# A change to a kernel

A Trainium2 kernel in raw Bass. Each change is traced through the code before it is run; then its result is given, and at the end why.

## The inputs

From the reference program:

~~~python
kernel_name = 'mk_conv_seq_d2_conv_nchw192_r2_9e36c9'
~~~

The reference program's inputs, by name, type and shape:

~~~text
x: float32 [8, 96, 64, 64]
L0_conv_plk_filter: float32 [96, 1, 17, 17]
L0_conv_bn1_gamma: float32 [96]
L0_conv_bn1_beta: float32 [96]
L0_conv_bn1_mean: float32 [96]
L0_conv_bn1_var: float32 [96]
L0_conv_pw_weight: float32 [96, 96]
L0_conv_bn2_gamma: float32 [96]
L0_conv_bn2_beta: float32 [96]
L0_conv_bn2_mean: float32 [96]
L0_conv_bn2_var: float32 [96]
L0_conv_se_w1: float32 [32, 96]
L0_conv_se_b1: float32 [32]
L0_conv_se_w2: float32 [96, 32]
L0_conv_se_b2: float32 [96]
L0_conv_gamma: float32 [1]
L1_conv_ln_g: float32 [96]
L1_conv_ln_b: float32 [96]
L1_conv_W_in: float32 [96, 384]
L1_conv_conv_w: float32 [192, 4]
L1_conv_conv_b: float32 [192]
L1_conv_W_xproj: float32 [192, 38]
L1_conv_W_dt: float32 [6, 192]
L1_conv_b_dt: float32 [192]
L1_conv_A_log: float32 [192, 16]
L1_conv_D: float32 [192]
L1_conv_W_out: float32 [192, 96]
~~~

## The kernel

This version passes the check below. Parts that the changes do not touch are left out, as marked.

~~~python
from contextlib import ExitStack
from functools import partial
import concourse.bass as bass
from concourse import mybir
F32 = mybir.dt.float32
BF16 = mybir.dt.bfloat16
ALU = mybir.AluOpType
ACT = mybir.ActivationFunctionType
AX_X = mybir.AxisListType.X
P = 128
B, C, H, W = 8, 96, 64, 64
L = H * W
BN_EPS = 1e-5
LN_EPS = 1e-5
K = 17
PAD = K // 2
XH = W // 2
SHIFTS = PAD + 1
NEAR = PAD // 2
XP = XH + 2 * NEAR
CB = 4
BATCHES = C // CB
FCOLS = SHIFTS * 2
FROWS = 2 * K
YG = 4
NYG = H // YG
DI = 192
HALF = DI // 2
DS = 16
DR = 6
DCONV = 4
T = 1024
SL = 512
NS = L // SL
CHUNKS = L // T
HALO = DCONV - 1
XN = T + 2 * HALO
GC = P // DS
UNITS = DI // GC
HU = UNITS // 2
QN = 32 // GC
ITERS = B * CHUNKS
# ... lines 43 to 47 left out
def wait(eng, sem, count, when=True):
    if when is True or not isinstance(when, (bool, int)) or when:
        eng.wait_ge(sem, count)
def over_slices(eng, *stages):
    most = max(lead for lead, _ in stages)
    def image(b, last=False):
        for s in range(NS):
            for lead, what in stages:
                if s + lead < NS:
                    what(b, s + lead)
                elif not last:
                    what(b + 1, s + lead - NS)
    for s in range(most):
        for lead, what in stages:
            if s >= most - lead:
                what(0, s - (most - lead))
    image(0)
# ... lines 65 to 70 stand in the diff
def load_exp_ln(nc):
    nc.scalar.add_instruction(mybir.InstLoadActFuncSet(name=nc.get_next_instruction_name(), act_func_set_id=EXP_LN, ins=[], outs=[]))
def convolution(nc, d, hs):
    with ExitStack() as ctx:
        def sb(name, shape, dt=F32):
            return ctx.enter_context(nc.sbuf_tensor(name, shape, dt))
        def sem(name):
            return ctx.enter_context(nc.semaphore(name))
# ... lines 79 to 92 left out
        pw = [ctx.enter_context(nc.psum_tensor(f"pw{i}", [P, SL], F32)) for i in range(2)]
# ... lines 94 to 109 left out
        after = [range(NYG // CB * i, NYG // CB * (i + 1)) for i in range(CB)]
# ... lines 111 to 239 left out
def pointwise(nc, d, hs, gate):
    with ExitStack() as ctx:
        def sb(name, shape, dt=F32):
            return ctx.enter_context(nc.sbuf_tensor(name, shape, dt))
        def sem(name):
            return ctx.enter_context(nc.semaphore(name))
        HID = 32
        GROUPS = B * XH // 4
        GPB = GROUPS // B
# ... lines 249 to 259 left out
        sums = sb("sums", [C, GROUPS])
# ... lines 261 to 279 left out
        loads = [(ident[:, :], d["ident"]), (wpw[:, :], d["pw_t"]), (se1[:, :], d["se_w1_t"]), (se2[:, :], d["se_w2_t"]),
                 (b1[:, :], d["se_b1"].unsqueeze(1)), (b2[:, :], d["se_b2"].unsqueeze(1)),
                 (gam[:, :], d["gamma"].partition_broadcast(C))]
# ... lines 283 to 355 left out
def normalise(nc, d, gate):
    RING = 8
    NM = 4
    with ExitStack() as ctx:
        def sb(name, shape, dt=F32):
            return ctx.enter_context(nc.sbuf_tensor(name, shape, dt))
        def sem(name):
            return ctx.enter_context(nc.semaphore(name))
# ... lines 364 to 381 left out
        stored = [sem(f"ln_stored{i}") for i in range(RING)]
# ... lines 383 to 402 left out
                def load(b, s):
                    r = s % RING
                    after(sp, added, NS * b + s - RING + 1)
                    sp.dma_start(h_in[:, r, :], d["act_scr"][b, :, s * SL:(s + 1) * SL]).then_inc(loaded[r], 16)
                    sp.dma_start(x_in[:, r, :], d["x_tok"][b, :, s * SL:(s + 1) * SL]).then_inc(loaded[r], 16)
# ... lines 408 to 416 left out
                def add(b, s):
                    r = s % RING
                    dve.wait_ge(loaded[r], 32 * (NS // RING * b + s // RING + 1))
                    after(dve, mean_ready, NS * b + s - RING + 1)
                    nc.vector.scalar_tensor_tensor(x1[:, r, :], h_in[:, r, :], gate[:, bass.ds(b, 1)], x_in[:, r, :],
                                                   ALU.mult, ALU.add).then_inc(added, 1)
# ... lines 423 to 462 left out
                def store(b, s):
                    act.wait_ge(affine, NS * b + s + 1)
                    act.dma_start(xn[b, :, HALO + s * SL:HALO + (s + 1) * SL], xo[:, s % RING, :]).then_inc(stored[s % RING], 16)
# ... lines 466 to 475 left out
def tap_rows():
    pieces = []
    for tap in range(DCONV):
        lo = 0
        while lo < C:
# ... lines 481 to 483 left out
            lo = hi
# ... lines 485 to 487 left out
def weights(nc, d, w):
    with ExitStack() as ctx:
        def sb(name, shape, dt=F32):
            return ctx.enter_context(nc.sbuf_tensor(name, shape, dt))
        def sem(name):
            return ctx.enter_context(nc.semaphore(name))
        w_in = sb("w_in", [P, 3, DI])
        taps = sb("taps", [P, 3, DI])
        wx = sb("wx", [P, 2, DR + 2 * DS])
        states = sb("states", [3 * DS, DS])
        vectors = sb("vectors", [P, 3, 2, 2])
        skip = sb("skip", [P, 2])
        a_log = sb("a_log", [P, QN, UNITS])
        ident = sb("ident_w", [P, DI])
        w_loaded = sem("w_loaded")
# ... lines 503 to 505 left out
        loads = []
        for tap, lo, hi, j, at in tap_rows():
            rows = slice(at, at + hi - lo)
            loads.append((w_in[rows, j, :], d["w_in"][lo:hi, 0:DI]))
            loads.append((taps[rows, j, :], d["conv_taps"][tap * DI:(tap + 1) * DI].partition_broadcast(hi - lo)))
# ... lines 511 to 519 stand in the diff
        for k in range(QN):
            rows = slice(32 * k, 32 * k + 32)
            loads.append((w["gather"][rows, :], d["gather"].rearrange("(g s) n -> g s n", s=DS)[:, 0:4, 32 * k:32 * k + 32]))
            for q in range(QN):
                loads.append((a_log[rows, q, :], d["a_log"].rearrange("(g s) n -> g s n", s=DS)[:, 4 * q:4 * q + 4, :]))
        with nc.Block() as block:
            @block.sync
            def _(sp):
                for dst, src in loads[0::2]:
                    sp.dma_start(dst, src).then_inc(w_loaded, 16)
            @block.scalar
            def _(act):
                for dst, src in loads[1::2]:
                    act.dma_start(dst, src).then_inc(w_loaded, 16)
                act.wait_ge(w_loaded, 16 * len(loads))
                for k in range(QN):
                    rows = slice(32 * k, 32 * k + 32)
                    nc.scalar.activation(w["a"][rows, :].rearrange("p (m q) -> p q m", q=QN),
                                         a_log[rows, :, :].rearrange("p q (m k) -> p q m k", k=QN)[:, :, :, k], ACT.Exp).then_inc(a_exp, 1)
                act.wait_ge(a_exp, QN)
                nc.scalar.mul(w["a"][:, :], w["a"][:, :], -1.0)
            @block.vector
            def _(dve):
                nc.vector.memset(w["low"][:, :, :], 0.0).then_inc(low_zero, 1)
                dve.wait_ge(w_loaded, 16 * len(loads))
                nc.vector.tensor_tensor(w["conv"][:, :, :], w_in[:, :, :], taps[:, :, :], ALU.mult)
                for q in range(QN):
                    nc.vector.tensor_copy(w["spread"][:, q, :].rearrange("p (c s) -> p c s", s=4),
                                          states[:, 4 * q:4 * q + 4].unsqueeze(1).broadcast_to([3 * DS, 32, 4]))
                dve.wait_ge(low_zero, 1)
                nc.vector.tensor_copy(w["low"][:, :, 0:DR], wx[:, :, 0:DR])
                nc.vector.tensor_copy(w["low"][:, :, 32:64], wx[:, :, DR:])
                for k, to in enumerate((w["conv_b"], w["dt_b"], skip)):
                    for col, at, h, lo, hi in channel_rows():
                        rows = slice(at, at + hi - lo)
                        last = nc.vector.tensor_copy(to[rows, col:col + 1], vectors[rows, k, col, h:h + 1])
                last.then_inc(skip_ready, 1)
                dve.wait_ge(skip_ready, 1)
                nc.vector.tensor_scalar(w["skip"][:, 0:P], ident[:, 0:P], skip[:, 0:1], None, ALU.mult)
                nc.vector.tensor_scalar(w["skip"][:, P:DI], ident[:, P:DI], skip[:, 1:2], None, ALU.mult)
def scan(nc, d, w):
    with ExitStack() as ctx:
        def sb(name, shape, dt=F32):
            return ctx.enter_context(nc.sbuf_tensor(name, shape, dt))
        def sem(name):
            return ctx.enter_context(nc.semaphore(name))
# ... lines 566 to 571 left out
        NDA, NSLOT, NHR, NHC = 4, 3, 4, 6
# ... lines 573 to 582 left out
        ends = sb("ends", [P, 3, UNITS])
# ... lines 584 to 586 left out
        low = sb("low", [P, SL])
        y_sb = sb("y_sb", [P, SL])
        soft = sb("soft", [P, T + SL])
# ... lines 590 to 595 stand in the diff
        zeroed = sem("zeroed")
        b_spread = sem("b_spread")
        decay_ready = sem("decay_ready")
# ... lines 599 to 602 left out
        carried = sem("carried")
# ... lines 604 to 606 left out
        y_stored = sem("y_stored")
        xn_in = sem("xn_in")
        prep_done = sem("prep_done")
        prep_out = sem("prep_out")
# ... lines 611 to 620 left out
        b_in = {q: sem(f"b_in{q}") for q in POOL_QUADS}
        dt_stored = pair("dt_stored")
# ... lines 623 to 628 stand in the diff
        PART = (slice(0, SL), slice(SL, T), slice(T, T + SL))
        HALVES = (slice(0, T), slice(T, T + SL))
# ... lines 631 to 637 stand in the diff
        XN_AT = 2
        BC_AT, B_RAW_AT, B_SPLIT_STORE_AT, STACK_AT = 4, 7, 12, 15
        B_AT = tuple(11 + i for i in range(len(POOL_QUADS)))
        C_AT = (16, 18, 20, 22)
        DT_STORE_AT = (7, 13)
# ... lines 643 to 648 stand in the diff
        def by_dve(n):
            return sum(1 for m in range(n) if m not in BY_POOL)
# ... lines 651 to 661 left out
        def earlier(lag, u, n, it, dr):
            if isinstance(u, int) and u < lag:
# ... lines 664 to 666 left out
            return u - lag, n - lag + UNITS, it - (1 - dr), 1 - dr
        def later(lead, u, n, it, dr):
# ... lines 669 to 685 stand in the diff
                        n = m + LEAD
                        where = (n, it, dr) if n < UNITS else (n - UNITS, it + dr, 1 - dr)
                        for kind, what in tasks:
                            if kind == "front":
                                what(UNITS * p + n, *where)
# ... lines 691 to 702 stand in the diff
                def ready(*counts):
                    return [c if isinstance(c, int) else sp.snap(sp.to_reg(c)) for c in counts]
                def tokens(it, dr):
                    return it % CHUNKS * T if dr == 0 else it % CHUNKS * -T + (CHUNKS - 1) * T
                def rows_by_four(scr, g):
                    return scr[g, :, :, :].rearrange("c b t -> c (b t)").unsqueeze(1).broadcast_to([32, 4, 2 * T])
                def load_dt(u, n, it, dr):
                    pn = 2 * it + dr
                    stored, free = ready(16 * 4 * (pn + 1), u - 8)
# ... lines 712 to 718 left out
                def load_u(u, n, it, dr):
# ... lines 720 to 726 left out
                    if n == 16:
                        sp.wait_ge(u_stored[1], stored)
                    wait(sp, drive_ready, dve_free, not first)
                    wait(sp, pool_drive, pool_free, not first)
                    r, _ = place(n, dr)
                    sp.dma_start(u_rep[r][:, :, :].rearrange("p b t -> p (b t)"), rows_by_four(d["u_scr"][dr], n // 8)).then_inc(u_in[r], 16)
                def front(u, n, it, dr):
                    if isinstance(u, int) and u == 0:
                        load_dt(0, 0, it, dr)
                        load_u(0, 0, it, dr)
                    if n % 8 == 0:
# ... lines 738 to 752 stand in the diff
                        sp.wait_ge(prep_out, out)
                        for s in range(2):
                            sp.dma_start(bc[:, s * SL:(s + 1) * SL], low[64 * s + 32:64 * s + 64, :]).then_inc(bc_stored, 16)
                    if m == B_RAW_AT:
                        stored, free = ready(32 * (pn + 1), 16 * pn)
                        sp.wait_ge(bc_stored, stored)
                        wait(sp, b_split_stored, free, pn)
                        sp.dma_start(b3[:, 0, :], bc[0:DS, :].rearrange("s (g c) -> (s g) c", c=P)).then_inc(b_raw_in, 16)
                    if m == B_SPLIT_STORE_AT:
                        made, = ready(2 * (pn + 1))
# ... lines 763 to 780 left out
                    for h in range(2):
# ... lines 782 to 792 left out
                        if m == U_STORE_AT[h]:
# ... lines 794 to 797 left out
                            for j in range(4):
# ... lines 799 to 801 left out
                                else:
                                    steps = slice(j // 2 * SL, j // 2 * SL + SL)
                                    sp.dma_start(d["u_scr"][dr][2, :, j % 2, steps], u_sb[rows, T:]).then_inc(u_stored[h], 16)
                def back(m, p, it, dr):
                    if m in Y_STORE_AT:
                        g = Y_STORE_AT.index(m)
                        made, = ready(NG * p + g + 1)
                        sp.wait_ge(y_ready, made)
                        for b in range(2):
                            for i in range(2):
                                at = 32 * (2 * b + i)
# ... lines 813 to 821 stand in the diff
                for q in range(QN):
                    sp.wait_ge(c_in[q], 16 * (LAST + 1))
                for q in POOL_QUADS:
                    sp.wait_ge(b_in[q], 16 * (LAST + 1))
                for h in range(2):
                    sp.wait_ge(dt_stored[h], 16 * 4 * (LAST + 1))
                    sp.wait_ge(u_stored[h], 16 * 4 * (LAST + 1))
# ... lines 829 to 834 left out
            def _(pe):
# ... lines 836 to 849 left out
                def back(m, p, it, dr):
# ... lines 851 to 865 left out
                    if m % 8 == SKIP_AT:
                        for b in range(2):
                            for i in range(2):
                                at = 32 * (2 * b + i)
                                if g < 2:
                                    rows, cols, steps = slice(0, P), slice(64 * g + 32 * b, 64 * g + 32 * b + 32), PART[i]
# ... lines 872 to 878 stand in the diff
                        j = CONV_AT[g].index(m)
                        if j == 0:
# ... lines 881 to 886 stand in the diff
                            for s in range(2):
                                mm = nc.tensor.matmul(prep_ps[64 * s:64 * s + 64, :], w["conv"][:, j, P:DI], xn[:, j, PART[s]],
# ... lines 889 to 898 stand in the diff
                            rows = slice(64 * s, 64 * s + 64)
                            mm = nc.tensor.matmul(prep_ps[rows, :], w["low"][rows, 1, :], xa[dr][rows, PART[2]], start=False, stop=True)
                        mm.then_inc(prep_done, 1)
                    if m in DT_AT:
                        g = DT_AT.index(m)
                        pe.wait_ge(prep_out, NPREP * pn + 4 + g)
                        if g < 2:
                            rows = slice(64 * g, 64 * g + DR)
                            mm = nc.tensor.matmul(prep_ps[:, :], w["dt"][rows, 0:P], low[rows, :], start=True, stop=True)
                        else:
                            for s in range(2):
# ... lines 910 to 916 stand in the diff
                    g, q, b = group(n)
                    by_pool_here = n in BY_POOL
                    places = NSLOT if by_pool_here else NDA
                    wait(act, scanned, u - places + 1, not isinstance(u, int) or u >= places)
                    if n == CARRY_AT:
                        act.wait_ge(kept, u - CARRY_AT)
                    r, loads = place(n, dr)
                    if n % 8 == 0:
                        act.wait_ge(dt_in[r], 16 * (NG * it + loads))
                    col = (2 * g + b) * QN + q
                    to = u_ps[n % NSLOT] if by_pool_here else decay[by_dve(n) % NDA]
                    nc.scalar.activation(to[:, :], dt_rep[r][:, b, :], ACT.Exp, scale=w["a"][:, col:col + 1]).then_inc(decay_ready, 1)
                    if n == CARRY_AT:
                        _, _, itv, drv = earlier(CARRY_AT + 1, u, n, it, dr)
                        at = drv * UNITS + (itv % CHUNKS) // (CHUNKS - 1) * ((2 - drv) * UNITS)
                        nc.scalar.copy(carry[:, drv, :], ends[:, :, :].rearrange("p d n -> p (d n)")[:, bass.ds(at, UNITS)]).then_inc(carried, 1)
# ... lines 933 to 955 stand in the diff
                        wait(act, bc_stored, 32 * pn, pn)
                        nc.scalar.copy(low[:, :], prep_ps[:, :]).then_inc(prep_out, 1)
                    if m in DT_AT:
                        g = DT_AT.index(m)
                        h = g // 2
                        if g != 1:
                            wait(act, u_ready, 2 * (pn - 1) + h + 1, pn)
                            wait(act, dt_stored[h], 64 * pn, pn)
                        act.wait_ge(prep_done, NPREP * pn + 5 + g)
                        nc.scalar.activation(soft[:, PART[g]], prep_ps[:, :], ACT.Abs, bias=w["dt_b"][:, h:h + 1])
                        nc.scalar.activation(dt_sb[:, PART[g]], prep_ps[:, :], ACT.Relu, bias=w["dt_b"][:, h:h + 1]).then_inc(prep_out, 1)
                        if g >= 1:
                            act.wait_ge(prep_out, NPREP * pn + 5 + g)
                            nc.scalar.activation(soft[:, HALVES[h]], soft[:, HALVES[h]], ACT.Exp, scale=-1.0).then_inc(soft_step, 1)
                            act.wait_ge(soft_step, 2 * (2 * pn + h) + 1)
                            nc.scalar.activation(soft[:, HALVES[h]], soft[:, HALVES[h]], ACT.Ln, bias=1.0).then_inc(soft_step, 1)
                def back(n, p, it, dr):
                    if n == 0 or n % 8:
                        return
                    g = n // 8 - 1
# ... lines 976 to 984 stand in the diff
                nc.vector.memset(carry[:, :, :], 0.0).then_inc(summed, NHC)
                nc.vector.memset(ends[:, 2, :], 0.0).then_inc(zeroed, 1)
                dve.wait_ge(zeroed, 1)
                def drive(v, nv, itv, drv):
# ... lines 989 to 992 left out
                    r, loads = place(nv, drv)
                    if nv % 8 == 0:
                        dve.wait_ge(u_in[r], 16 * (NG * itv + loads))
                    dve.wait_ge(b_spread, drives(nv, 2 * itv + drv))
                    nc.vector.tensor_tensor(slot[:, :], slot[:, :], u_rep[r][:, b, :], ALU.mult).then_inc(drive_ready, 1)
                def scan_unit(v, nv, itv, drv):
                    dve.wait_ge(decay_ready, v + 1)
# ... lines 1000 to 1006 stand in the diff
                        dve.wait_ge(pool_drive, pool_drives(nv, 2 * itv + drv))
                        factor, term = slot, drive_p[by_pool(nv) % 2]
                    else:
                        dve.wait_ge(drive_ready, drives(nv, 2 * itv + drv))
                        factor, term = decay[by_dve(nv) % NDA], slot
                    nc.vector.tensor_tensor_scan(hring[nv % NHR][:, ::step], factor[:, ::step], term[:, ::step],
                                                 carry[:, drv, nv:nv + 1], ALU.mult, ALU.add).then_inc(scanned, 1)
                def front(u, n, it, dr):
                    if (was := earlier(DRIVE_LAG, u, n, it, dr)) is not None:
# ... lines 1016 to 1022 stand in the diff
                    if nv not in BY_POOL:
                        return
                    g, q, b = group(nv)
                    r, loads = place(nv, drv)
                    k = by_pool(nv)
                    pool.wait_ge(u_in[r], 16 * (NG * itv + loads))
                    pool.wait_ge(b_in[q], 16 * (2 * itv + drv + 1))
                    was = BY_POOL[k - 2] if k >= 2 else BY_POOL[k - 2] - UNITS
                    wait(pool, scanned, v - (nv - was) + 1, not isinstance(v, int) or v >= nv - was)
                    nc.gpsimd.tensor_tensor(drive_p[k % 2][:, :], u_rep[r][:, b, :], b_rep[q][:, :], ALU.mult).then_inc(pool_drive, 1)
                def front(u, n, it, dr):
# ... lines 1034 to 1036 left out
                    v, nv, itv, drv = was
                    q = group(nv)[1]
                    if nv < 8 and nv % 2 == 0:
                        pool.wait_ge(c_in[q], 16 * (2 * itv + drv + 1))
                    pool.wait_ge(scanned, v + 1)
# ... lines 1042 to 1048 stand in the diff
                            nc.gpsimd.tensor_tensor(dt_sb[:, HALVES[h]], soft[:, HALVES[h]], dt_sb[:, HALVES[h]], ALU.add).then_inc(dt_ready, 1)
                        if m == U_AT[h]:
                            pool.wait_ge(dt_ready, 2 * pn + h + 1)
                            pool.wait_ge(silu_done, pn + 1)
                            wait(pool, u_stored[h], 64 * pn, pn)
                            nc.gpsimd.tensor_tensor(u_sb[:, HALVES[h]], dt_sb[:, HALVES[h]], xa[dr][:, HALVES[h]], ALU.mult).then_inc(u_ready, 1)
                    if m == BSPLIT_AT:
                        pool.wait_ge(b_raw_in, 16 * (pn + 1))
                        nc.gpsimd.tensor_tensor(b3[:, 1, :], b3[:, 0, :], upper(b3[:, 0, :]), ALU.subtract).then_inc(b_split, 1)
                        pool.wait_ge(b_split, 2 * pn + 1)
                        nc.gpsimd.tensor_tensor(b3[:, 2, :], b3[:, 1, :], upper(b3[:, 1, :]), ALU.subtract).then_inc(b_split, 1)
                run(pool, ("front", front), ("prep", prep))
# ... lines 1061 to 1069 stand in the diff
        w_out = sb("w_out", [HALF, 2, C])
        yf = sb("yf", [HALF, R, 2, SL])
        yb = sb("yb", [HALF, R, 2, SL])
        xz = sb("xz", [C, R, SL])
        ys = sb("ys", [HALF, R, 2, SL])
        sz = sb("sz", [HALF, R, 2, SL])
        yg = sb("yg", [HALF, R, 2, SL])
        res = sb("res", [C, R, SL])
# ... lines 1078 to 1080 left out
        o_loaded = [sem(f"o_loaded{i}") for i in range(R)]
        o_stored = [sem(f"o_stored{i}") for i in range(R)]
        y_sum = sem("y_sum")
        z_made = sem("z_made")
        z_silu = sem("z_silu")
        gated = sem("gated")
        projected = sem("projected")
        res_ready = sem("res_ready")
        with nc.Block() as block:
            @block.sync
# ... lines 1091 to 1157 stand in the diff
    return {n: ctx.enter_context(nc.sbuf_tensor("w_" + n, s, t)) for n, (s, t) in shapes.items()}
def vision_mixer_kernel(nc, d):
    d["act_scr"] = nc.dram_tensor("act_scr", [B, C, L], F32, kind="Internal").ap()
    d["xn_scr"] = nc.dram_tensor("xn_scr", [B, C, L + 2 * HALO], F32, kind="Internal").ap()
    d["y_scr"] = [nc.dram_tensor(f"y_scr{i}", [B, DI, L], F32, kind="Internal").ap() for i in range(2)]
    d["dt_scr"] = [nc.dram_tensor(f"dt_scr{i}", [DI // 64, 32, 2, T], F32, kind="Internal").ap() for i in range(2)]
# ... lines 1164 to 1166 left out
    with nc.sbuf_tensor("gate", [C, B], F32) as gate:
        with nc.sbuf_tensor("hs", [P, C * B * XH], F32) as hs:
# ... lines 1169 to 1184 left out
    cols = np.empty((2, K, C, SHIFTS, 2), np.float32)
# ... lines 1186 to 1243 left out
~~~

## The check

Each version is built for the chip and then run in the instruction-level simulator with its race detector on. The run must end, and the outputs must be finite and agree with the reference within bounds. A version can fail by a data race, a semaphore race, a deadlock, NaN or inf, wrong values, a read of memory that it has not written, or a refusal by the build. The simulator fills memory that was never written with NaN and refuses most reads of bytes that still belong to an earlier tile. The race detector takes semaphore waits and drains, with what follows from them, as order. Queue order serves between TensorE's matmuls and transposes, except in the row-tile case below; on another engine it does not order a compute instruction's write after an earlier compute instruction's read, whatever the distance. It also counts as data races, when nothing orders them, two engines on one PSUM bank and 32-partition quadrant, reads included; two matmuls from different row tiles of one tiling mode into one bank and quadrant; and two Pool instructions in which different Q7 cores both read or both write the same 16 partitions, the cores being counted from each operand's start partition. A wait on an engine's compute instruction covers its earlier compute instructions. Most reads of SBUF or PSUM bytes last written under another tensor's name are refused, padding included.

## Change 1, to the kernel above

~~~diff
--- before.py
+++ after.py
@@ -65,6 +65,12 @@
     with eng.Fori(1, B - 1) as b:
         image(b)
     image(B - 1, last=True)
+def over_last(eng, *stages):
+    most = max(lead for lead, _ in stages)
+    for s in range(-most, NS):
+        for lead, what in stages:
+            if 0 <= s + lead < NS:
+                what(s + lead)
 def after(eng, sem, count):
     if not isinstance(count, int) or count > 0:
         eng.wait_ge(sem, count)
@@ -511,9 +517,11 @@
         for col, at, h, lo, hi in channel_rows():
             rows = slice(at, at + hi - lo)
             loads.append((wx[rows, col, :], d["w_x"][lo:hi, h, :]))
+            loads.append((w["out"][rows, col, :], d["w_out"][lo:hi, h, :]))
             for k, name in enumerate(("conv_b", "dt_b", "skip")):
                 loads.append((vectors[rows, k, col, :], d[name][lo:hi, :]))
         loads += [(w["dt"][64 * s:64 * s + DR, :], d["w_dt"]) for s in range(2)]
+        loads.append((w["z"][:, :], d["w_in"][:, DI:2 * DI]))
         loads.append((ident[:, 0:P], d["ident"]))
         loads += [(ident[64 * s:64 * s + 64, P:DI], d["ident"][0:64, 0:64]) for s in range(2)]
         loads += [(states[i * DS:(i + 1) * DS, :], d["ident"][0:DS, 0:DS]) for i in range(3)]
@@ -590,6 +598,11 @@
         dt_sb = sb("dt_sb", [P, T + SL])
         u_sb = sb("u_sb", [P, T + SL])
         b3 = sb("b3", [P, 3, P])
+        y_fwd = sb("y_fwd", [P, SL + SL // 2])
+        y_bwd = sb("y_bwd", [P, SL + SL // 2])
+        z_sb = sb("z_sb", [P, SL + SL // 2])
+        xz = sb("xz", [C, SL])
+        res = sb("res", [C, SL])
         u_ps = [ctx.enter_context(nc.psum_tensor(f"u_ps{i}", [P, 2 * SL], F32)) for i in range(NSLOT)]
         y_ps = ctx.enter_context(nc.psum_tensor("y_ps", [P, SL], F32))
         prep_ps = ctx.enter_context(nc.psum_tensor("prep_ps", [P, SL], F32))
@@ -623,6 +636,15 @@
         u_stored = pair("u_stored")
         dt_in = pair("dt_in")
         u_in = pair("u_in")
+        slice_in = sem("slice_in")
+        z_made = sem("z_made")
+        z_out = sem("z_out")
+        z_silu = sem("z_silu")
+        y_sum = sem("y_sum")
+        gated = sem("gated")
+        projected = sem("projected")
+        res_ready = sem("res_ready")
+        out_stored = sem("out_stored")
         CARRY_AT = 10
         SKIP_AT = 3
         NPREP = 7
@@ -631,7 +653,7 @@
         SILU_AT = 0
         LOW_AT = 2
         DT_AT = (4, 5, 6)
-        CONV_AT = ((8, 9, 10), (12, 13, 14), (16, 17, 18))
+        CONV_AT = ((9, 10, 11), (13, 14, 15), (17, 18, 19))
         SUM_AT = (6, 11)
         U_AT = (8, 13)
         BSPLIT_AT = 10
@@ -643,6 +665,9 @@
         U_STORE_AT = (9, 15)
         TAP_ROWS = tap_rows()
         NG = UNITS // 8
+        SLICE_AT, Z_AT = 14, (21, 22)
+        SUM_Y_AT, GATE_AT, PROJECT_AT, RES_AT, OUT_STORE_AT = 1, 3, 7, 8, 10
+        SLICE_DMAS = 7
         Y_STORE_AT = tuple(8 * (g + 1) + 2 if g < NG - 1 else UNITS for g in range(NG))
         NPD = len(BY_POOL)
         NDD = UNITS - NPD
@@ -669,17 +694,20 @@
             if n + lead < UNITS:
                 return u + lead, n + lead, it, dr
             return u + lead, n + lead - UNITS, it + dr, 1 - dr
+        OUT_LAG = 2 * CHUNKS
+        def slice_of(it):
+            return it // CHUNKS - 1, (it + 1) % CHUNKS * T
         def run(eng, *tasks):
             for kind, pn in (("conv", 0), ("prep", 0), ("conv", 1)):
                 for m in range(UNITS):
                     for has, what in tasks:
                         if has == kind:
-                            what(m, pn, 0, pn)
+                            what(m, pn, 0, pn, False)
             for n in range(LEAD):
                 for kind, what in tasks:
                     if kind == "front":
                         what(n, n, 0, 0)
-            with eng.Fori(0, ITERS) as it:
+            def iteration(it, gates, slices):
                 for dr in range(2):
                     p = 2 * it + dr
                     for m in range(UNITS):
@@ -691,12 +719,21 @@
                             elif kind == "back":
                                 what(m, p, it, dr)
                             elif kind == "prep":
-                                what(m, p + 1, it + dr, 1 - dr)
-                            else:
-                                what(m, p + 2, it + 1, dr)
+                                what(m, p + 1, it + dr, 1 - dr, slices[dr])
+                            elif kind == "conv":
+                                what(m, p + 2, it + 1, dr, slices[dr])
+                            elif kind == "gate" and gates[dr]:
+                                what(m, p + 1 - OUT_LAG, it + dr, 1 - dr)
+                            elif kind == "slice" and slices[dr]:
+                                what(m, p - OUT_LAG, it, dr)
                     for kind, what in tasks:
                         if kind == "back":
                             what(UNITS, p, it, dr)
+            with eng.Fori(0, CHUNKS - 1) as it:
+                iteration(it, (False, False), (False, False))
+            iteration(CHUNKS - 1, (False, True), (False, False))
+            with eng.Fori(CHUNKS, ITERS) as it:
+                iteration(it, (True, True), (True, True))
         with nc.Block() as block:
             @block.sync
             def _(sp):
@@ -738,15 +775,15 @@
                         load_dt(*later(8, u, n, it, dr))
                     if n % 8 == 2:
                         load_u(*later(6, u, n, it, dr))
-                def conv(m, pn, it, dr):
+                def conv(m, pn, it, dr, slicing):
                     if m == XN_AT:
                         it = it if isinstance(it, int) else it % ITERS
                         wait(sp, prep_done, NPREP * (pn - 1) + 3, not isinstance(pn, int) or pn > 0)
                         for tap, lo, hi, j, at in TAP_ROWS:
                             first = tokens(it, dr) + (tap if dr == 0 else 2 * HALO - tap)
                             sp.dma_start(xn[at:at + hi - lo, j, :], d["xn_scr"][it // CHUNKS, lo:hi, bass.ds(first, T)]).then_inc(xn_in, 16)
-                def prep(m, pn, it, dr):
-                    first = isinstance(pn, int)
+                def prep(m, pn, it, dr, slicing):
+                    first = isinstance(pn, int) and pn == 0
                     bc = d["bc_scr"][dr]
                     if m == BC_AT:
                         out, = ready(NPREP * pn + 4)
@@ -813,9 +850,30 @@
                                 row = 32 * (2 * g + b)
                                 sp.dma_start(d["y_scr"][dr][it // CHUNKS, row:row + 32, bass.ds(tokens(it, dr) + i * SL, SL)],
                                              y_sb[at:at + 32, :]).then_inc(y_stored, 16)
-                run(sp, ("front", front), ("prep", prep), ("conv", conv), ("back", back))
+                def gate(m, k, it, dr):
+                    if m == SLICE_AT:
+                        image, at = slice_of(it)
+                        at = at + dr * SL
+                        made, free, stored = ready(2 * k, k, 64 * NG * (k + OUT_LAG - 1))
+                        wait(sp, z_made, made, k)
+                        wait(sp, projected, free, k)
+                        sp.wait_ge(y_stored, stored)
+                        sp.dma_start(xz[:, :], d["xn_scr"][image, :, bass.ds(at + HALO, SL)]).then_inc(slice_in, 16)
+                        for to, scr in ((y_fwd, d["y_scr"][0]), (y_bwd, d["y_scr"][1])):
+                            sp.dma_start(to[:, 0:SL], scr[image, 0:P, bass.ds(at, SL)]).then_inc(slice_in, 16)
+                            for s in range(2):
+                                sp.dma_start(to[64 * s:64 * s + 64, SL:], scr[image, P:DI, bass.ds(at + s * (SL // 2), SL // 2)]).then_inc(slice_in, 16)
+                def slice_out(m, k, it, dr):
+                    if m == OUT_STORE_AT:
+                        image, at = slice_of(it)
+                        made, = ready(k + 1)
+                        sp.wait_ge(res_ready, made)
+                        sp.dma_start(d["out"][image, :, bass.ds(at + dr * SL, SL)], res[:, :]).then_inc(out_stored, 16)
+                run(sp, ("front", front), ("prep", prep), ("conv", conv), ("back", back), ("gate", gate), ("slice", slice_out))
                 LAST = 2 * ITERS
                 sp.wait_ge(y_stored, 16 * 4 * NG * LAST)
+                sp.wait_ge(slice_in, 16 * SLICE_DMAS * (LAST - OUT_LAG + 1))
+                sp.wait_ge(out_stored, 16 * (LAST - OUT_LAG))
                 sp.wait_ge(xn_in, 96 * (LAST + 2))
                 sp.wait_ge(b_raw_in, 16 * (LAST + 1))
                 sp.wait_ge(stack_in[0], 16 * (ITERS + 1))
@@ -872,7 +930,7 @@
                                 else:
                                     rows, cols, steps = slice(64 * i, 64 * i + 64), slice(P + 32 * b, P + 32 * b + 32), PART[2]
                                 nc.tensor.matmul(y_ps[at:at + 32, :], w["skip"][rows, cols], xa[dr][rows, steps], start=False, stop=False)
-                def conv(m, pn, it, dr):
+                def conv(m, pn, it, dr, slicing):
                     for g in range(3):
                         if m not in CONV_AT[g]:
                             continue
@@ -881,6 +939,8 @@
                             if g == 0:
                                 pe.wait_ge(xn_in, 96 * (pn + 1))
                             wait(pe, prep_out, NPREP * pn + g, not isinstance(pn, int) or pn + g > 0)
+                            if g == 0 and slicing:
+                                pe.wait_ge(res_ready, pn - 1 - OUT_LAG)
                         if g < 2:
                             mm = nc.tensor.matmul(prep_ps[:, :], w["conv"][:, j, 0:P], xn[:, j, PART[g]], start=(j == 0), stop=(j == 2))
                         else:
@@ -889,10 +949,12 @@
                                                       start=(j == 0), stop=(j == 2))
                         if j == 2:
                             mm.then_inc(prep_done, 1)
-                def prep(m, pn, it, dr):
+                def prep(m, pn, it, dr, slicing):
                     if m == LOW_AT:
                         pe.wait_ge(silu_done, pn + 1)
                         pe.wait_ge(prep_out, NPREP * pn + 3)
+                        if slicing:
+                            pe.wait_ge(z_out, 2 * (pn - OUT_LAG))
                         for s in range(2):
                             nc.tensor.matmul(prep_ps[64 * s:64 * s + 64, :], w["low"][:, 0, :], xa[dr][:, PART[s]], start=True, stop=False)
                         for s in range(2):
@@ -910,7 +972,28 @@
                                 rows = slice(64 * s, 64 * s + DR)
                                 mm = nc.tensor.matmul(prep_ps[64 * s:64 * s + 64, :], w["dt"][rows, P:DI], low[rows, :], start=True, stop=True)
                         mm.then_inc(prep_done, 1)
-                run(pe, ("front", front), ("back", back), ("prep", prep), ("conv", conv))
+                def gate(m, k, it, dr):
+                    if m == Z_AT[0]:
+                        pe.wait_ge(slice_in, 16 * SLICE_DMAS * (k + 1))
+                        pe.wait_ge(prep_out, NPREP * (k + OUT_LAG + 1) + 3)
+                        nc.tensor.matmul(prep_ps[:, :], w["z"][:, 0:P], xz[:, :], start=True, stop=True).then_inc(z_made, 1)
+                    if m == Z_AT[1]:
+                        pe.wait_ge(z_out, 2 * k + 1)
+                        for s in range(2):
+                            mm = nc.tensor.matmul(prep_ps[64 * s:64 * s + 64, 0:SL // 2], w["z"][:, P:DI], xz[:, s * (SL // 2):(s + 1) * (SL // 2)],
+                                                  start=True, stop=True)
+                        mm.then_inc(z_made, 1)
+                def slice_out(m, k, it, dr):
+                    if m == PROJECT_AT:
+                        pe.wait_ge(gated, k + 1)
+                        pe.wait_ge(prep_out, NPREP * (k + OUT_LAG + 2))
+                        for s in range(2):
+                            cols = slice(s * (SL // 2), (s + 1) * (SL // 2))
+                            nc.tensor.matmul(prep_ps[0:C, cols], w["out"][:, 0, :], y_bwd[:, cols], start=True, stop=False)
+                            mm = nc.tensor.matmul(prep_ps[0:C, cols], w["out"][64 * s:64 * s + 64, 1, :], y_bwd[64 * s:64 * s + 64, SL:],
+                                                  start=False, stop=True)
+                        mm.then_inc(projected, 1)
+                run(pe, ("front", front), ("back", back), ("prep", prep), ("slice", slice_out), ("conv", conv), ("gate", gate))
             @block.scalar
             def _(act):
                 def front(u, n, it, dr):
@@ -933,23 +1016,26 @@
                     if (was := earlier(NDA, u, n, it, dr)) is not None:
                         v, nv, itv, drv = was
                         if nv == 0:
-                            wait(act, carried, 2 * itv + drv, not isinstance(v, int))
+                            wait(act, carried, 2 * itv + drv, not isinstance(v, int) or v >= UNITS)
                         end = T - 1 if drv == 0 else 0
                         act.wait_ge(scanned, v + 1)
                         nc.scalar.copy(ends[:, drv, nv:nv + 1], hring[nv % NHR][:, end:end + 1]).then_inc(kept, 1)
-                def conv(m, pn, it, dr):
+                def conv(m, pn, it, dr, slicing):
                     for g in range(3):
                         if m == CONV_AT[g][-1]:
                             wait(act, silu_done, pn, pn)
                             act.wait_ge(prep_done, NPREP * pn + g + 1)
                             nc.scalar.activation(xc[:, PART[g]], prep_ps[:, :], ACT.Identity,
                                                  bias=w["conv_b"][:, g // 2:g // 2 + 1]).then_inc(prep_out, 1)
-                def prep(m, pn, it, dr):
+                def prep(m, pn, it, dr, slicing):
                     if m == SILU_AT:
                         wait(act, y_ready, NG * (pn - 1), pn)
                         wait(act, u_ready, 2 * (pn - 1), pn)
                         act.wait_ge(prep_out, NPREP * pn + 3)
                         nc.scalar.activation(xa[dr][:, :], xc[:, :], ACT.Silu).then_inc(silu_done, 1)
+                        if slicing:
+                            act.wait_ge(z_out, 2 * (pn - OUT_LAG))
+                            nc.scalar.activation(z_sb[:, :], z_sb[:, :], ACT.Silu).then_inc(z_silu, 1)
                         load_exp_ln(nc)
                     if m == LOW_AT:
                         act.wait_ge(prep_done, NPREP * pn + 4)
@@ -976,9 +1062,22 @@
                     act.wait_ge(summed, NHC + UNITS * p + n)
                     act.wait_ge(y_stored, 64 * (NG * p + g))
                     nc.scalar.copy(y_sb[:, :], y_ps[:, :]).then_inc(y_ready, 1)
+                def gate(m, k, it, dr):
+                    if m == Z_AT[0]:
+                        wait(act, gated, k, k)
+                        act.wait_ge(z_made, 2 * k + 1)
+                        nc.scalar.copy(z_sb[:, 0:SL], prep_ps[:, :]).then_inc(z_out, 1)
+                    if m == Z_AT[1]:
+                        act.wait_ge(z_made, 2 * k + 2)
+                        nc.scalar.copy(z_sb[:, SL:], prep_ps[:, 0:SL // 2]).then_inc(z_out, 1)
+                def slice_out(m, k, it, dr):
+                    if m == RES_AT:
+                        act.wait_ge(projected, k + 1)
+                        wait(act, out_stored, 16 * k, k)
+                        nc.scalar.copy(res[:, :], prep_ps[0:C, :]).then_inc(res_ready, 1)
                 act.wait_ge(zeroed, 1)
                 load_exp_ln(nc)
-                run(act, ("back", back), ("front", front), ("prep", prep), ("conv", conv))
+                run(act, ("back", back), ("front", front), ("prep", prep), ("slice", slice_out), ("conv", conv), ("gate", gate))
             @block.vector
             def _(dve):
                 nc.vector.memset(ends[:, 0:2, :], 0.0).then_inc(carried, 1)
@@ -1000,7 +1099,7 @@
                     wait(dve, c_applied, v - NHR + 1, not isinstance(v, int) or v >= NHR)
                     wait(dve, kept, v - NHR + 1, not isinstance(v, int) or v >= NHR)
                     if nv == 0:
-                        wait(dve, carried, 2 * itv + drv, not isinstance(v, int))
+                        wait(dve, carried, 2 * itv + drv, not isinstance(v, int) or v >= UNITS)
                     step = 1 if drv == 0 else -1
                     slot = u_ps[nv % NSLOT]
                     if nv in BY_POOL:
@@ -1016,7 +1115,15 @@
                         drive(*was)
                     if (was := earlier(SCAN_LAG, u, n, it, dr)) is not None:
                         scan_unit(*was)
-                run(dve, ("front", front))
+                def slice_out(m, k, it, dr):
+                    if m == SUM_Y_AT:
+                        dve.wait_ge(slice_in, 16 * SLICE_DMAS * (k + 1))
+                        nc.vector.tensor_tensor(y_fwd[:, :], y_fwd[:, :], y_bwd[:, :], ALU.add).then_inc(y_sum, 1)
+                    if m == GATE_AT:
+                        dve.wait_ge(y_sum, k + 1)
+                        dve.wait_ge(z_silu, k + 1)
+                        nc.vector.tensor_tensor(y_bwd[:, :], y_fwd[:, :], z_sb[:, :], ALU.mult).then_inc(gated, 1)
+                run(dve, ("front", front), ("slice", slice_out))
             @block.gpsimd
             def _(pool):
                 def drive(v, nv, itv, drv):
@@ -1042,7 +1149,7 @@
                     pool.wait_ge(summed, v + 1)
                     nc.gpsimd.tensor_tensor(hc[nv % NHC][:, :], hring[nv % NHR][:, :], c_rep[q][:, :],
                                             ALU.mult).then_inc(c_applied, 1)
-                def prep(m, pn, it, dr):
+                def prep(m, pn, it, dr, slicing):
                     for h in range(2):
                         if m == SUM_AT[h]:
                             pool.wait_ge(soft_step, 2 * (2 * pn + h) + 2)
@@ -1061,9 +1168,9 @@
 def output(nc, d):
     with ExitStack() as ctx:
         def sb(name, shape, dt=F32):
-            return ctx.enter_context(nc.sbuf_tensor(name, shape, dt))
+            return ctx.enter_context(nc.sbuf_tensor("last_" + name, shape, dt))
         def sem(name):
-            return ctx.enter_context(nc.semaphore(name))
+            return ctx.enter_context(nc.semaphore("last_" + name))
         R = 4
         NO = 4
         w_z = sb("w_z", [C, DI])
@@ -1091,67 +1198,67 @@
             def _(sp):
                 sp.dma_start(w_z[:, :], d["w_in"][:, DI:2 * DI]).then_inc(o_weights, 16)
                 sp.dma_start(w_out[:, :, :], d["w_out"]).then_inc(o_weights, 16)
-                def load(b, s):
+                def load(s):
                     r = s % R
-                    after(sp, y_sum, NS * b + s - R + 1)
-                    after(sp, z_made, NS * b + s - R + 1)
+                    after(sp, y_sum, s - R + 1)
+                    after(sp, z_made, s - R + 1)
                     sl = slice(s * SL, (s + 1) * SL)
                     for t, src in ((yf, d["y_scr"][0]), (yb, d["y_scr"][1])):
-                        sp.dma_start(t[:, r, :, :], src[b, :, sl].rearrange("(h c) t -> c h t", h=2)).then_inc(o_loaded[r], 16)
-                    sp.dma_start(xz[:, r, :], d["xn_scr"][b, :, HALO + s * SL:HALO + (s + 1) * SL]).then_inc(o_loaded[r], 16)
-                over_slices(sp, (0, load))
+                        sp.dma_start(t[:, r, :, :], src[B - 1, :, sl].rearrange("(h c) t -> c h t", h=2)).then_inc(o_loaded[r], 16)
+                    sp.dma_start(xz[:, r, :], d["xn_scr"][B - 1, :, HALO + s * SL:HALO + (s + 1) * SL]).then_inc(o_loaded[r], 16)
+                over_last(sp, (0, load))
                 for r in range(R):
-                    sp.wait_ge(o_stored[r], 16 * (B * NS // R))
+                    sp.wait_ge(o_stored[r], 16 * (NS // R))
             @block.gpsimd
             def _(pool):
-                def add(b, s):
+                def add(s):
                     r = s % R
-                    pool.wait_ge(o_loaded[r], 48 * (NS // R * b + s // R + 1))
-                    after(pool, gated, NS * b + s - R + 1)
+                    pool.wait_ge(o_loaded[r], 48 * (s // R + 1))
+                    after(pool, gated, s - R + 1)
                     nc.gpsimd.tensor_tensor(ys[:, r, :, :], yf[:, r, :, :], yb[:, r, :, :], ALU.add).then_inc(y_sum, 1)
-                over_slices(pool, (0, add))
+                over_last(pool, (0, add))
             @block.tensor
             def _(pe):
                 pe.wait_ge(o_weights, 32)
-                def make_z(b, s):
-                    pe.wait_ge(o_loaded[s % R], 48 * (NS // R * b + s // R + 1))
-                    after(pe, z_silu, NS * b + s - 1)
+                def make_z(s):
+                    pe.wait_ge(o_loaded[s % R], 48 * (s // R + 1))
+                    after(pe, z_silu, s - 1)
                     for h in range(2):
                         last = nc.tensor.matmul(pz[s % 2][0:HALF, h * SL:(h + 1) * SL], w_z[:, h * HALF:(h + 1) * HALF],
                                                 xz[:, s % R, :], start=True, stop=True)
                     last.then_inc(z_made, 1)
-                def project(b, s):
-                    pe.wait_ge(gated, NS * b + s + 1)
-                    after(pe, res_ready, NS * b + s - NO + 1)
+                def project(s):
+                    pe.wait_ge(gated, s + 1)
+                    after(pe, res_ready, s - NO + 1)
                     for h in range(2):
                         last = nc.tensor.matmul(po[s % NO][0:C, :], w_out[:, h, :], yg[:, s % R, h, :], start=(h == 0), stop=(h == 1))
                     last.then_inc(projected, 1)
-                over_slices(pe, (2, make_z), (0, project))
+                over_last(pe, (2, make_z), (0, project))
             @block.scalar
             def _(act):
-                def gate(b, s):
-                    act.wait_ge(z_made, NS * b + s + 1)
-                    after(act, gated, NS * b + s - R + 1)
+                def gate(s):
+                    act.wait_ge(z_made, s + 1)
+                    after(act, gated, s - R + 1)
                     nc.scalar.activation(sz[:, s % R, :, :].rearrange("p h t -> p (h t)"), pz[s % 2][0:HALF, :], ACT.Silu).then_inc(z_silu, 1)
-                def store(b, s):
+                def store(s):
                     r = s % R
-                    act.wait_ge(projected, NS * b + s + 1)
-                    after(act, o_stored[r], 16 * (NS // R * b + s // R))
+                    act.wait_ge(projected, s + 1)
+                    after(act, o_stored[r], 16 * (s // R))
                     nc.scalar.copy(res[:, r, :], po[s % NO][0:C, :]).then_inc(res_ready, 1)
-                    act.wait_ge(res_ready, NS * b + s + 1)
-                    act.dma_start(d["out"][b, :, s * SL:(s + 1) * SL], res[:, r, :]).then_inc(o_stored[r], 16)
-                over_slices(act, (3, gate), (0, store))
+                    act.wait_ge(res_ready, s + 1)
+                    act.dma_start(d["out"][B - 1, :, s * SL:(s + 1) * SL], res[:, r, :]).then_inc(o_stored[r], 16)
+                over_last(act, (3, gate), (0, store))
             @block.vector
             def _(dve):
-                def multiply(b, s):
+                def multiply(s):
                     r = s % R
-                    dve.wait_ge(y_sum, NS * b + s + 1)
-                    dve.wait_ge(z_silu, NS * b + s + 1)
-                    after(dve, projected, NS * b + s - R + 1)
+                    dve.wait_ge(y_sum, s + 1)
+                    dve.wait_ge(z_silu, s + 1)
+                    after(dve, projected, s - R + 1)
                     nc.vector.tensor_tensor(yg[:, r, :, :], ys[:, r, :, :], sz[:, r, :, :], ALU.mult).then_inc(gated, 1)
-                over_slices(dve, (0, multiply))
+                over_last(dve, (0, multiply))
 def mixer_weights(nc, ctx):
-    shapes = {"conv": ([P, 3, DI], F32), "low": ([P, 2, 64], F32), "dt": ([64 + DR, DI], F32),
+    shapes = {"conv": ([P, 3, DI], F32), "z": ([C, DI], F32), "out": ([P, 2, C], F32), "low": ([P, 2, 64], F32), "dt": ([64 + DR, DI], F32),
               "a": ([P, UNITS], F32),
               "spread": ([3 * DS, QN, P], BF16), "gather": ([P, 32], F32),
               "conv_b": ([P, 2], F32), "dt_b": ([P, 2], F32), "skip": ([P, DI], F32)}
~~~

### Trace

1. The hunks in order.
- `over_last`: a helper for the last image alone.
- `weights`: DMAs into `w["out"]` and `w["z"]`.
- `scan` buffers: `y_fwd`, `y_bwd`, `z_sb` [128,768]; `xz`, `res` [96,512]; nine semaphores.
- Constants: `CONV_AT` one step later; new step numbers.
- `run`: split into it=0..2, it=3 (Python int), it=4..31, with `gate` and `slice` tasks.
- SP, PE, ACT, DVE: `gate`, `slice_out`, extra waits on `prep_ps`; two `carried` conditions and `first` altered.
- `output`: only image B-1, names prefixed `last_`.
- `mixer_weights`: shapes for `z` and `out`.

2. Indices. CHUNKS=4, OUT_LAG=8, ITERS=32. `gate` runs with k=p-7 from p=7 (k=0) to p=63 (k=56), 57 times. `slice` runs with k=p-8 for p=8..63, 56 times. `slice_of(4)` is image 0 at 1024, then 2048, 3072 and 0 for it=5, 6, 7; it=28..31 gives image 6. That is 7 images of 8 slices, and `output` does `B - 1`. Gate 56 has `slice_of(32)` = (7, 1024), in bounds. The final waits 16*7*57 and 16*56 match.

3. Are the y values in DRAM when loaded? Gate k waits for `64 * NG * (k + OUT_LAG - 1)`, which is all stores of phases up to k+6. For k=0 that is phases 0..6; tokens 1024.. come forward from p=2 and backward from p=5. Tokens 0 are written backward by it=3, p=7; they are loaded with it=7. At m=14 phase p has already issued its first store (m=10), which followed `y_ready`, and ACT had waited `y_stored` at 64*NG*p. So the count cannot be filled by later increments. Closed.

4. Slice buffers. Seven DMAs: one into `xz`, three each into the y buffers; readers wait 112*(k+1). Reload waits `z_made` 2k (both readers of `xz`) and `projected` k (the reader of `y_bwd`, itself after `gated`, which is after the read of `y_fwd`). DVE overwrites `y_bwd` after its own read of it: `dve.wait_ge(y_sum, k + 1)` orders that. One group is in flight at a time, so `slice_in` is not met by a mixture.

5. `z_sb`. Copies wait `gated` >= k before writing. In-place Silu waits `z_out` 2*(pn-8); with pn=p+1 that is 2(p-7), and gates through phase p-1 number p-7. DVE waits `z_silu` k+1 = p-7. `z_sb[:, SL:]` is filled by the second copy, so all 768 columns are written. `res` is rewritten only after `out_stored` 16*k, and stored after `res_ready` k+1. Closed.

6. `prep_ps` between PE and ACT. After phase p's conv, `prep_out` is 7(p+2)+3 (prologue 10, phase 0 ends at 17). z1 waits `NPREP * (k + OUT_LAG + 1) + 3` with k+9=p+2: equal. z2 waits `z_out` 2k+1. The next LOW waits 2(p'-7), covering z2's read. Projection waits 7(p+2), exactly after the third DT read. Conv at m=9 waits `res_ready` pn-9 = p-7, the slice of this same phase. ACT's `RES_AT` waits `projected`. So no engine pair meets in that bank.

7. Deadlock in one phase, p=8. ACT m=0 makes the Silu; DVE m=1 sums, m=3 gates; PE m=7 projects after DT at m=4..6; ACT m=8 copies; PE m=9 starts conv. SP m=14 needs `projected` from m=7. PE m=21 needs conv read by ACT at m=19 and SP's m=14 loads; ACT m=21 needs that matmul; PE m=22 needs ACT m=21. Each of these waits points to an earlier m, or to a task placed before it. The exact lags `LEAD` and `SCAN_LAG` are left out, but no printed wait points forward.

8. The int iteration, it=3. Conditions that meant "first time" by `isinstance` now see u above 144 and pn=7, 8, 9. `carried` gets `or v >= UNITS`; `first` gets `and pn == 0`; others compare with a bound (`u >= places`, `v >= NHR`) or test `pn`. In `load_u` the definition of `first` is left out, so whether `not first` holds there cannot be read. `k`=0 at gate 0 makes `wait` skip, correctly.

9. Weights. `w["out"][rows, col, :]` uses the same `channel_rows()` as `wx`, whose 128 rows in both columns are copied whole into `low`; hence all rows of `w["out"]` exist, column 1 holding channels 128..191 in rows 0..63 and again 64..127. `w_loaded` is awaited at `16 * len(loads)`, which grows with the list. `w["z"]` is [96,192]. The SBUF tensor names `w_z`, `w_out` would clash with those of `output`; hence `last_`.

10. Row tiles in the projection. For s=0: a K=128 matmul into `prep_ps[0:C, 0:256]`, then K=64 on rows 0..63. For s=1: K=128 into columns 256..511, then K=64 on rows 64..127. The two K=64 matmuls are different row tiles of one mode, and write quadrants 0..2 of one bank. The Trainium skill's PSUM page says that such writes at the same time collide. Are they ordered? No semaphore stands between them, but the s=1 K=128 matmul does, and it occupies all rows in another tiling mode. Each half-row matmul is next to a full-row one, and a full-row and a half-row matmul are not two row tiles of one mode, so queue order half, full, half carries through. The TensorE page also has matmuls starting and completing in program order. Passing code already has full then half (LOW). A pairwise rule without transitivity would still flag the pair; this is the open risk.

11. PSUM bits. The s=1 `start=True` clears the bank's bits, not data; columns 0..255 are finished by then, so nothing is lost. In z2 the two M=64 writes lie in different quadrants, and ACT reads only 0..255, all written. M=96 leaves partitions 96..127 unread.

12. Operand legality. DVE's inputs all start at partition 0 in SBUF. The K=64 operands both start at 64s. Pool gets nothing in PSUM. SBUF growth is about 14.5 KiB per partition; the total cannot be formed from the printed lines.

13. `output`. `load` waits `s - R + 1`, and `o_loaded` 48*(s//R+1); with NS=8 each ring slot is used twice, and the last wait is 16*(NS//R)=32. `over_last` from s=-most keeps leads 2 and 3. Consistent.

14. Every counted buffer closes. The riskiest new access is the second K=64 matmul of `PROJECT_AT`, kept apart from the first by the K=128 `start=True` matmul; if that does not count as order, the first failure is a data race. A pass is somewhat more likely.

Verdict before the run: it passes the check (chance of passing: 60 in 100).

### Result

The version failed with a data race.

~~~text
PsumBankConflict: PSUM bank conflict (core 0): PE WRITE(prep_ps) and the earlier PE WRITE(prep_ps) both use PSUM bank 7, partitions 0-31, and nothing orders them: the earlier instruction is PE instruction #3959 and engine PE is only synchronized with PE instructions through #3951. PSUM collision: two Tensor Engine matmuls from different row tiles (stationary operands at SBUF partitions 0 and 64, tiling mode 64x128) write the same PSUM bank quadrant (partitions 0-95 and 0-95) without ordering. The PE array runs different row tiles of one tiling mode concurrently; on trn2 this is NRT error 1004 (PSUM_COLLISION) at 4 or more fp32 columns per matmul and silently wrong sums at 1-2 columns.
Prior Instruction I-5840 :  PE Matmult out=[dt.float32@prep_ps_set:[[512, 96], [1, 256]]] in=[dt.float32@y_bwd_set+512:[[768, 64], [1, 256]], dt.float32@w_out_set+96:[[192, 64], [1, 96]]] start_tensor_calc=False stop_tensor_calc=True tile_size=(64, 128) tile_position=(0, 0) 
Current Instruction I-5842 :  PE Matmult out=[dt.float32@prep_ps_set+256:[[512, 96], [1, 256]]] in=[dt.float32@y_bwd_set+49664:[[768, 64], [1, 256]], dt.float32@w_out_set+12384:[[192, 64], [1, 96]]] start_tensor_calc=False stop_tensor_calc=True tile_size=(64, 128) tile_position=(64, 0)  update:S[projected]++1
~~~

## Trying a fix

Step 10 found this pair and left it as its open risk. I-5840 is the `s=0` half-row matmul at tile position (0, 0), I-5842 the `s=1` one at (64, 0). Both write bank 7, partitions 0-95. PE #3959 is synchronised only through #3951, so the intervening K=128 matmul supplies no order. A completion wait must separate the halves.

~~~diff
--- before.py
+++ after.py
@@ -855,5 +855,5 @@
                         image, at = slice_of(it)
                         at = at + dr * SL
-                        made, free, stored = ready(2 * k, k, 64 * NG * (k + OUT_LAG - 1))
+                        made, free, stored = ready(2 * k, 2 * k, 64 * NG * (k + OUT_LAG - 1))
                         wait(sp, z_made, made, k)
                         wait(sp, projected, free, k)
@@ -989,9 +989,11 @@
                         pe.wait_ge(prep_out, NPREP * (k + OUT_LAG + 2))
                         for s in range(2):
+                            if s == 1:
+                                pe.wait_ge(projected, 2 * k + 1)
                             cols = slice(s * (SL // 2), (s + 1) * (SL // 2))
                             nc.tensor.matmul(prep_ps[0:C, cols], w["out"][:, 0, :], y_bwd[:, cols], start=True, stop=False)
                             mm = nc.tensor.matmul(prep_ps[0:C, cols], w["out"][64 * s:64 * s + 64, 1, :], y_bwd[64 * s:64 * s + 64, SL:],
                                                   start=False, stop=True)
-                        mm.then_inc(projected, 1)
+                            mm.then_inc(projected, 1)
                 run(pe, ("front", front), ("back", back), ("prep", prep), ("slice", slice_out), ("conv", conv), ("gate", gate))
             @block.scalar
@@ -1073,5 +1075,5 @@
                 def slice_out(m, k, it, dr):
                     if m == RES_AT:
-                        act.wait_ge(projected, k + 1)
+                        act.wait_ge(projected, 2 * k + 2)
                         wait(act, out_stored, 16 * k, k)
                         nc.scalar.copy(res[:, :], prep_ps[0:C, :]).then_inc(res_ready, 1)
~~~

Each projection half now increments `projected`, and PE waits for `2 * k + 1` before starting the second, so the first row tile has completed. SP needs `2 * k` and ACT `2 * k + 2`, matching two increments per slice. The next increment always follows the counted ones, and the new wait depends only on an earlier PE matmul, so no cycle appears. The remaining risk is a later fault in the slice tasks or `output`, which this early stop may have hidden. Chance of passing: 84 in 100.

The patched version passed the check.

The check confirms that the wait on `2 * k + 1` separates the two half-row matmuls and that the doubled counts on SP and ACT close; the patched version was not run on a chip. The try misread one number of the message: #3959 is the earlier matmul, I-5840, and at I-5842 PE was synchronised with PE instructions only through #3951. This cures the fault and keeps the change. Placed at the top of `s == 1`, the wait also holds the K=128 matmul, though only the K=64 one needs it.

## Why change 1 failed

By the check, queue order does not serve between matmuls from different row tiles of one tiling mode into one bank and quadrant. By the Trainium skill's PSUM page, writes from different row tiles of one tiling mode to one bank and quadrant can collide, and software must order them. A matmul in another mode between them earned no credit here.

Nothing protected these lines before the change, which itself brought in the projection on `prep_ps`. Whether the full-array matmul in between would keep the pair apart on a chip was not run.

The trace in hindsight. Step 10 found the exact pair, argued it away with "queue order half, full, half carries through", and still kept it as an open risk. The argument was assumed: the check does not take an intervening matmul of another tiling mode as order between two row tiles. Starting and completing in program order, also cited there, does not exclude overlap.

Its appeal to LOW fails too. LOW does have full then half, but its two halves write `prep_ps[rows, :]` with the same `rows = slice(64 * s, 64 * s + 64)` as the operands, so the two row tiles have different quadrants. `SKIP_AT` is likewise protected: the output start `at = 32 * (2 * b + i)` gives each matmul its own quadrant. In the projection both halves write `prep_ps[0:C, cols]`, and only the columns differ.

Step 6's "no engine pair meets in that bank" concerns PE against ACT and does not cover PE against PE. Step 14 rightly named the pair as the riskiest access, but the verdict rested on the assumed order.

To carry over. When a change adds matmuls from different row tiles of one tiling mode, such as two with K=64 whose operands start at partitions 0 and 64, compare their outputs by bank and 32-partition quadrant. Disjoint columns do not separate them, and under this check neither did a full-array matmul issued between them; a wait on the first one's completion did.
